# A change to a kernel

A Trainium2 kernel in Tile. Each change is traced through the code before it is run; then its result is given, and at the end why.

## The inputs

From the reference program:

~~~python
kernel_name = 'mk_adj_preln_d2_adj_512_3f3451'
def setup_inputs(seed: int = 0):
    np.random.seed(seed)
    _w = jnp.asarray
    def _rec_inputs():
        import jax
        import jax.numpy as jnp
        _gk = jax.random.key(seed)
        x = -0.0002928 + 1 * jax.random.normal(jax.random.fold_in(_gk, 1), (32, 512, 512), jnp.float32)
        _a = jax.random.bernoulli(jax.random.fold_in(_gk, 2), 0.0078125, (512, 512))
        _af = _a.astype(jnp.float32)
        adj = _af
        return x, adj
    x, adj = _rec_inputs()
    def _L0_gnn_setup():
        import jax, jax.numpy as jnp
        import numpy as np
        B, N, D, H = (4, 2048, 512, 8)
        HD = D // H
        key = jax.random.key(seed)
        ks = jax.random.split(key, 10)
        x = jax.random.normal(ks[0], (B, N, D), dtype=jnp.float32)
        adj = (jax.random.uniform(ks[1], (N, N)) < 0.1).astype(jnp.float32)
        s = 1.0 / np.sqrt(D)
        Wq = jax.random.normal(ks[2], (D, D), dtype=jnp.float32) * s
        Wk = jax.random.normal(ks[3], (D, D), dtype=jnp.float32) * s
        Wv = jax.random.normal(ks[4], (D, D), dtype=jnp.float32) * s
        Wo = jax.random.normal(ks[5], (D, D), dtype=jnp.float32) * s
        bq = jnp.zeros((D,), jnp.float32)
        bk = jnp.zeros((D,), jnp.float32)
        bv = jnp.zeros((D,), jnp.float32)
        bo = jnp.zeros((D,), jnp.float32)
        return {'x': x, 'adj': adj, 'Wq': Wq, 'bq': bq, 'Wk': Wk, 'bk': bk, 'Wv': Wv, 'bv': bv, 'Wo': Wo, 'bo': bo}
    _L0_gnn_all = _L0_gnn_setup()
    _L0_gnn_in = {k: v for k, v in _L0_gnn_all.items() if k in ('Wq', 'bq', 'Wk', 'bk', 'Wv', 'bv', 'Wo', 'bo', )}
    del _L0_gnn_all
    def _L1_gnn_setup():
        import jax, jax.numpy as jnp
        import numpy as np
        ALPHA = 0.2
        key = jax.random.key(seed)
        k0, k1, k2, k3 = jax.random.split(key, 4)
        B, N, C, F = (64, 1024, 512, 512)
        x = jax.random.normal(k0, (B, N, C), dtype=jnp.float32)
        W = jax.random.normal(k1, (C, F), dtype=jnp.float32) * (1.414 / np.sqrt(C + F))
        a = jax.random.normal(k2, (2 * F, 1), dtype=jnp.float32) * (1.414 / np.sqrt(2 * F + 1))
        beta = jnp.ones((1,), dtype=jnp.float32)
        mask = (jax.random.uniform(k3, (N, N)) < 0.3).astype(jnp.float32)
        return {'x': x, 'W': W, 'a': a, 'beta': beta, 'mask': mask}
    _L1_gnn_all = _L1_gnn_setup()
    _L1_gnn_in = {k: v for k, v in _L1_gnn_all.items() if k in ('W', 'a', 'beta', )}
    del _L1_gnn_all
    return {
        "x": x,
        "adj": adj,
        "L0_gnn_Wq": _L0_gnn_in["Wq"],
        "L0_gnn_bq": _L0_gnn_in["bq"],
        "L0_gnn_Wk": _L0_gnn_in["Wk"],
        "L0_gnn_bk": _L0_gnn_in["bk"],
        "L0_gnn_Wv": _L0_gnn_in["Wv"],
        "L0_gnn_bv": _L0_gnn_in["bv"],
        "L0_gnn_Wo": _L0_gnn_in["Wo"],
        "L0_gnn_bo": _L0_gnn_in["bo"],
        "L1_gnn_W": _L1_gnn_in["W"],
        "L1_gnn_a": _L1_gnn_in["a"],
        "L1_gnn_beta": _L1_gnn_in["beta"],
    }
~~~

## The kernel

This version passes the check below. Lines that stand in the diff are not repeated here, as marked.

~~~python
from contextlib import ExitStack
import concourse.bass as bass
import concourse.tile as tile
from concourse import mybir
from concourse.bass import ts
# ... lines 6 to 18 stand in the diff
def kernel_body(
    ctx: ExitStack,
    tc: tile.TileContext,
    x: bass.AP,
    adj: bass.AP,
    Wq: bass.AP,
    bq: bass.AP,
    Wk: bass.AP,
    bk: bass.AP,
    Wv: bass.AP,
    bv: bass.AP,
    Wo: bass.AP,
    bo: bass.AP,
    W: bass.AP,
    a: bass.AP,
    beta: bass.AP,
    out: bass.AP,
# ... lines 36 to 292 stand in the diff
]
_OUTS = [((32, 512, 512), "float32")]
def kernel(**inputs):
    import numpy as _np
    import concourse.bacc as _bacc
    import concourse.tile as _tile
    from concourse import mybir as _mybir
    from concourse.bass_utils import run_bass_kernel_spmd as _run
    nc = _bacc.Bacc("TRN2", target_bir_lowering=False, num_devices=1)
    arrays, args = {}, []
    for name in _INS:
        a = _np.ascontiguousarray(inputs[name])
        arrays[f"in_{name}_dram"] = a
        args.append(nc.dram_tensor(f"in_{name}_dram", a.shape, _mybir.dt.from_np(a.dtype), kind="ExternalInput").ap())
    for i, (shape, dtype) in enumerate(_OUTS):
        dt = _mybir.dt.from_np(_np.dtype(dtype))
        args.append(nc.dram_tensor(f"out_{i}_dram", shape, dt, kind="ExternalOutput").ap())
    with _tile.TileContext(nc) as tc:
        kernel_body(tc, *args)
    r = _run(nc, [arrays], core_ids=[0])
    got = tuple(r.results[0][f"out_{i}_dram"] for i in range(len(_OUTS)))
    return got[0]
~~~

## The check

Each version is built for the chip and then run in the instruction-level simulator with its race detector on. The run must end, and the outputs must be finite and agree with the reference within bounds. A version can fail by a data race, a semaphore race, a deadlock, NaN or inf, wrong values, a read of memory that it has not written, or a refusal by the build. The simulator fills memory that was never written with NaN and refuses most reads of bytes that still belong to an earlier tile. Tile gives a tile its slot at its first write; tiles of one tag take their slots in the order in which the code first writes them, while other ready work may be reordered; a deadlock over slots is found when the kernel is built.

## Change 1, to the kernel above

~~~diff
--- before.py
+++ after.py
@@ -6,13 +6,21 @@
 from concourse.masks import make_identity
 from concourse._compat import with_exitstack
 F32 = mybir.dt.float32
+BF16 = mybir.dt.bfloat16
+I32 = mybir.dt.int32
 AF = mybir.ActivationFunctionType
 ALU = mybir.AluOpType
+AX = mybir.AxisListType
+PE_ONLY = {mybir.EngineType.PE}
 P = 128
+HD = 64
 NEG = -1e9
 EPS = 1e-5
 ALPHA = 0.2
 BIG = 3.0e38
+LIM0 = 30.0
+LIM1 = 40.0
+GROUP = 8
 def bcast_rows(ap, n):
     return bass.AP(tensor=ap.tensor, offset=ap.offset, ap=[[0, P], [1, n]])
 @with_exitstack
@@ -36,257 +44,548 @@
 ):
     nc = tc.nc
     B, N, D = x.shape
-    HD = 64
     T = N // P
     C = D // P
-    NPAIR = D // (2 * HD)
+    NP = D // P
     const = ctx.enter_context(tc.tile_pool(name="const", bufs=1))
-    work = ctx.enter_context(tc.tile_pool(name="work", bufs=2))
-    psum = ctx.enter_context(tc.tile_pool(name="psum", bufs=2, space=bass.MemoryType.PSUM))
-    def load_x(b):
-        xt = work.tile([P, T, D], F32, name="x", tag="x", bufs=2)
-        nc.sync.dma_start(xt, x[b].rearrange("(t p) d -> p t d", p=P))
-        return xt
-    x_next = load_x(0)
+    def ctile(shape, name, dt=F32):
+        return const.tile(shape, dt, name=name, tag=name)
     def load_w(ap, name):
-        w = const.tile([P, C, D], F32, name=name, tag=name)
+        w = ctile([P, C, D], name)
         nc.scalar.dma_start(w, ap.rearrange("(c p) f -> p c f", p=P))
         return w
     wq, wk, wv = load_w(Wq, "wq"), load_w(Wk, "wk"), load_w(Wv, "wv")
-    adj_sb = const.tile([P, T, N], F32, name="adj_sb", tag="adj_sb")
-    nc.sync.dma_start(adj_sb, adj.rearrange("(t p) k -> p t k", p=P))
     wo, w1 = load_w(Wo, "wo"), load_w(W, "w1")
-    bq_c = const.tile([P, C], F32, name="bq_c", tag="bq_c")
-    bk_c = const.tile([P, C], F32, name="bk_c", tag="bk_c")
-    for dst, src in ((bq_c, bq), (bk_c, bk)):
+    bq_c, bk_c, bv_c = ctile([P, C], "bq_c"), ctile([P, C], "bk_c"), ctile([P, C], "bv_c")
+    for dst, src in ((bq_c, bq), (bk_c, bk), (bv_c, bv)):
         nc.gpsimd.dma_start(
             dst, bass.AP(tensor=src.tensor, offset=src.offset, ap=[[1, P], [P, C]]),
             allow_slow_non_contiguous=True,
         )
-    bv_b = const.tile([P, D], F32, name="bv_b", tag="bv_b")
-    nc.gpsimd.dma_start(bv_b, bcast_rows(bv, D))
-    bo_b = const.tile([P, D], F32, name="bo_b", tag="bo_b")
-    nc.gpsimd.dma_start(bo_b, bcast_rows(bo, D))
-    beta_b = const.tile([P, 1], F32, name="beta_b", tag="beta_b")
+    beta_b = ctile([P, 1], "beta_b")
     nc.gpsimd.dma_start(beta_b, bcast_rows(beta, 1))
-    a_b = []
-    for g in range(2):
-        r = work.tile([P, D], F32, name=f"a_{g}", tag="pr", bufs=16)
-        nc.gpsimd.dma_start(r, bass.AP(tensor=a.tensor, offset=a.offset + g * D, ap=[[0, P], [1, D]]))
-        a_b.append(r)
-    ident = const.tile([P, P], F32, name="ident", tag="ident")
+    ident = ctile([P, P], "ident")
     make_identity(nc, ident)
-    mhalf = const.tile([P, T], F32, name="mhalf", tag="mhalf")
+    ones = ctile([P, P], "ones")
+    nc.gpsimd.memset(ones, 1.0)
+    mhalf = ctile([P, T], "mhalf")
     nc.gpsimd.memset(mhalf, -0.5)
-    nmask = const.tile([P, T, N], F32, name="nmask", tag="nmask")
-    nc.vector.tensor_scalar(nmask, adj_sb, -1.0, 1.0, op0=ALU.mult, op1=ALU.add)
-    nc.vector.tensor_scalar_mul(nmask, nmask, NEG)
-    wa = const.tile([P, 2, C], F32, name="wa", tag="wa")
-    wa2 = const.tile([P, C, P], F32, name="wa2", tag="wa2")
-    for c in range(C):
+    adjT = ctile([P, T, N], "adjT", BF16)
+    nmT = ctile([P, T, N], "nmT", BF16)
+    edge8 = ctile([P, N], "edge8")
+    wa1_r, wa2_r = ctile([P, D], "wa1_r"), ctile([P, D], "wa2_r")
+    c_row = ctile([P, D], "c_row")
+    qm, km = ctile([P, C, N], "qm", BF16), ctile([P, C, N], "km", BF16)
+    bmax = ctile([P, N], "bmax")
+    smax = ctile([P, 2 * T], "smax")
+    bad = ctile([P, T], "bad")
+    kv = ctile([P, C, 32], "kv")
+    flag = ctile([1, 1], "flag", I32)
+    def row_bcast(psum, work, col, name):
+        dg = work.tile([P, T, P], F32, name="dg" + name, tag="dg", bufs=1)
+        nc.vector.tensor_tensor(
+            dg, ident.unsqueeze(1).to_broadcast([P, T, P]),
+            col.unsqueeze(2).to_broadcast([P, T, P]), op=ALU.mult,
+        )
+        p = psum.tile([P, N], F32, name="pb" + name, tag="mm")
+        nc.tensor.matmul(p, ones, dg.rearrange("p t n -> p (t n)"), start=True, stop=True)
+        return p
+    with tc.tile_pool(name="setup", bufs=1) as work, tc.tile_pool(
+        name="setup_psum", bufs=2, space=bass.MemoryType.PSUM
+    ) as psum:
+        adj_sb = work.tile([P, T, N], F32, name="adj_sb", tag="adj_sb")
+        nc.sync.dma_start(adj_sb, adj.rearrange("(t p) k -> p t k", p=P))
+        deg = work.tile([P, T], F32, name="deg", tag="deg")
+        nc.vector.tensor_reduce(deg, adj_sb, axis=AX.X, op=ALU.max)
+        e0 = work.tile([P, T], F32, name="e0", tag="e0")
+        nc.vector.tensor_scalar(e0, deg, 0.0, 1.0, op0=ALU.is_equal, op1=ALU.mult)
+        sq = work.tile([P, T, N], F32, name="sq", tag="sq")
+        nc.vector.scalar_tensor_tensor(sq, adj_sb, -1.0, adj_sb, op0=ALU.add, op1=ALU.mult)
+        nc.vector.tensor_reduce(bad, sq, axis=AX.X, op=ALU.max, apply_absolute_value=True)
+        pe0 = row_bcast(psum, work, e0, "e0")
+        e0_r = work.tile([P, N], F32, name="e0_r", tag="e0_r")
+        nc.scalar.copy(e0_r, pe0)
+        nc.vector.tensor_scalar(edge8, e0_r, -(HD ** -0.5), HD ** -0.5, op0=ALU.mult, op1=ALU.add)
+        for k in range(T):
+            p = psum.tile([P, N], F32, name=f"pa_{k}", tag="mm")
+            for t in range(T):
+                nc.tensor.transpose(p[:, ts(t, P)], adj_sb[:, t, ts(k, P)], ident)
+            nc.scalar.copy(adjT[:, k, :], p)
+            m = work.tile([P, N], F32, name=f"m_{k}", tag="m", bufs=2)
+            nc.vector.tensor_tensor(m, p, e0_r, op=ALU.max)
+            nc.vector.tensor_scalar(nmT[:, k, :], m, -NEG, NEG, op0=ALU.mult, op1=ALU.add)
+        wa = work.tile([P, 2, C], F32, name="wa", tag="wa")
         for g in range(2):
-            scr = work.tile([P, D], F32, name="scr", tag="ln", bufs=4)
-            nc.vector.tensor_tensor_reduce(
-                scr, w1[:, c, :], a_b[g], 1.0, 0.0,
-                op0=ALU.mult, op1=ALU.add, accum_out=wa[:, g, c : c + 1],
-            )
-        nc.vector.tensor_copy(wa2[:, c, :], wa[:, 1, c : c + 1].to_broadcast([P, P]))
-    def norm_relu_T(xs, b, layer):
-        u = f"{b}_{layer}"
-        mv = work.tile([P, T, 2], F32, name=f"mv_{u}", tag="mv")
+            ar = work.tile([P, D], F32, name=f"a_{g}", tag="ar", bufs=2)
+            nc.gpsimd.dma_start(ar, bass.AP(tensor=a.tensor, offset=a.offset + g * D, ap=[[0, P], [1, D]]))
+            for c in range(C):
+                scr = work.tile([P, D], F32, name=f"scr_{g}_{c}", tag="scr", bufs=2)
+                nc.vector.tensor_tensor_reduce(
+                    scr, w1[:, c, :], ar, 1.0, 0.0,
+                    op0=ALU.mult, op1=ALU.add, accum_out=wa[:, g, c : c + 1],
+                )
+        for g, dst in ((0, wa1_r), (1, wa2_r)):
+            p = row_bcast(psum, work, wa[:, g, :], f"wa{g}")
+            nc.scalar.copy(dst, p)
+        nc.gpsimd.dma_start(c_row, bcast_rows(bo, D))
+        p = psum.tile([P, D], F32, name="pc", tag="mm")
+        for c in range(C):
+            r = work.tile([P, P], F32, name=f"bvr_{c}", tag="bvr", bufs=2)
+            nc.vector.tensor_copy(r, bv_c[:, c : c + 1].to_broadcast([P, P]))
+            nc.tensor.matmul(p, r, wo[:, c, :], start=c == 0, stop=c == C - 1)
+        nc.vector.tensor_add(c_row, c_row, p)
+        nc.vector.memset(bmax, 0.0)
+        nc.vector.memset(smax, 0.0)
+        nc.vector.memset(kv, 0.0)
+    fast = ExitStack()
+    work = fast.enter_context(tc.tile_pool(name="work", bufs=2))
+    psum = fast.enter_context(tc.tile_pool(name="psum", bufs=2, space=bass.MemoryType.PSUM))
+    def wtile(shape, name, tag, bufs, dt=F32):
+        return work.tile(shape, dt, name=name, tag=tag, bufs=bufs)
+    def stats(src, t, u, mv, rstd):
+        st = wtile([P, 6], f"st_{u}_{t}", "st", 4)
+        nc.vector.bn_stats(st, src)
+        nc.vector.bn_aggr(mv, st)
+        nc.vector.tensor_scalar_add(rstd, mv[:, 1:2], EPS)
+        nc.gpsimd.tensor_tensor(rstd, rstd, mhalf[:, 0:1], op=ALU.pow)
+    def load(b):
+        xs = []
         for t in range(T):
-            st = work.tile([P, 6], F32, name=f"st_{u}_{t}", tag="st", bufs=4)
-            nc.vector.bn_stats(st, xs[t])
-            nc.vector.bn_aggr(mv[:, t, :], st)
-        rstd = work.tile([P, T], F32, name=f"rstd_{u}", tag="rstd")
-        nc.vector.tensor_scalar_add(rstd, mv[:, :, 1], EPS)
-        nc.gpsimd.tensor_tensor(rstd, rstd, mhalf, op=ALU.pow)
-        xn = []
+            r = wtile([P, D], f"x_{b}_{t}", "x", 5)
+            nc.sync.dma_start(r, x[b, ts(t, P), :])
+            xs.append(r)
+        return xs
+    def norm0(b, xs):
         for t in range(T):
-            n = work.tile([P, D], F32, name=f"xn_{u}_{t}", tag="ln", bufs=4)
+            mv = wtile([P, 2], f"mv0_{b}_{t}", "mv0", 4)
+            rstd = wtile([P, 1], f"rs0_{b}_{t}", "rs0", 4)
+            stats(xs[t], t, f"a{b}", mv, rstd)
             nc.vector.tensor_scalar(
-                n, xs[t], mv[:, t, 0:1], rstd[:, t : t + 1], op0=ALU.subtract, op1=ALU.mult
-            )
-            xn.append(n)
-        hT = []
-        for c in range(C):
-            p = psum.tile([P, N], F32, name=f"pn_{u}_{c}", tag="tr")
-            for t in range(T):
-                nc.tensor.transpose(p[:, ts(t, P)], xn[t][:, ts(c, P)], ident)
-            h = work.tile([P, N], F32, name=f"hT_{u}_{c}", tag="hT", bufs=4)
-            nc.scalar.activation(h, p, AF.Relu)
-            hT.append(h)
-        return hT
-    def tok_matmul(hT, w, t, name):
-        p = psum.tile([P, D], F32, name=name, tag="mm")
-        for c in range(C):
-            nc.tensor.matmul(p, hT[c][:, ts(t, P)], w[:, c, :], start=c == 0, stop=c == C - 1)
-        return p
-    def front(b, xt):
-        hT = norm_relu_T([xt[:, t, :] for t in range(T)], b, 0)
-        xb = []
+                xs[t], xs[t], mv[:, 0:1], rstd, op0=ALU.subtract, op1=ALU.mult
+            )
+    def turn(b, xs, hT, c):
+        p = psum.tile([P, N], F32, name=f"pn_{b}_{c}", tag="mm")
         for t in range(T):
-            r = work.tile([P, D], F32, name=f"xb_{b}_{t}", tag="xb", bufs=4)
-            nc.gpsimd.tensor_add(r, xt[:, t, :], bo_b)
-            xb.append(r)
-        qT, kT, v = [], [], []
+            nc.tensor.transpose(p[:, ts(t, P)], xs[t][:, ts(c, P)], ident)
+        h = wtile([P, N], f"hT_{b}_{c}", "T", 10)
+        nc.scalar.activation(h, p, AF.Relu)
+        hT.append(h)
+    def proj_q(b, hT, f, qT):
+        p = psum.tile([P, N], F32, name=f"pq_{b}_{f}", tag="mm")
+        for c in range(C):
+            nc.tensor.matmul(p, wq[:, c, ts(f, P)], hT[c], start=c == 0, stop=c == C - 1)
+        qf = wtile([P, N], f"qf_{b}_{f}", "qf", 2)
+        nc.scalar.activation(qf, p, AF.Identity, bias=bq_c[:, f : f + 1])
+        q = wtile([P, N], f"qT_{b}_{f}", "qT", 6)
+        nc.gpsimd.tensor_tensor(q, qf, edge8, op=ALU.mult)
+        bound(b, qm[:, f, :], qf)
+        qT.append(q)
+    def proj_k(b, hT, f, kT):
+        p = psum.tile([P, N], F32, name=f"pk_{b}_{f}", tag="mm")
+        for c in range(C):
+            nc.tensor.matmul(p, wk[:, c, ts(f, P)], hT[c], start=c == 0, stop=c == C - 1)
+        k = wtile([P, N], f"kT_{b}_{f}", "kT", 6)
+        nc.scalar.activation(k, p, AF.Identity, bias=bk_c[:, f : f + 1])
+        bound(b, km[:, f, :], k)
+        kT.append(k)
+    def bound(b, m, v):
+        if b % GROUP == 0:
+            nc.vector.tensor_scalar(m, v, 0.0, 1.0, op0=ALU.abs_max, op1=ALU.mult)
+        else:
+            nc.vector.scalar_tensor_tensor(m, v, 0.0, m, op0=ALU.abs_max, op1=ALU.max)
+    def bound_group(b):
+        kx = wtile([P, C], f"kx_{b}", "kx", 1)
+        nc.vector.tensor_reduce(kx, km, axis=AX.X, op=ALU.max)
+        nc.vector.tensor_copy(kv[:HD, :, 0:1], kx[:HD].unsqueeze(2))
+        nc.vector.tensor_copy(kv[HD:, :, 1:2], kx[HD:].unsqueeze(2))
+        p = psum.tile([P, N], F32, name=f"pbd_{b}", tag="mm")
         for f in range(C):
-            for w, bias, dst, nm in ((wq, bq_c, qT, "q"), (wk, bk_c, kT, "k")):
-                p = psum.tile([P, N], F32, name=f"p{nm}_{b}_{f}", tag="mm")
-                for c in range(C):
-                    nc.tensor.matmul(p, w[:, c, ts(f, P)], hT[c], start=c == 0, stop=c == C - 1)
-                s = work.tile([P, N], F32, name=f"{nm}T_{b}_{f}", tag=nm + "T", bufs=4)
-                if nm == "q":
-                    nc.vector.tensor_scalar(
-                        s, p, bias[:, f : f + 1], HD ** -0.5, op0=ALU.add, op1=ALU.mult
-                    )
-                else:
-                    nc.scalar.activation(s, p, AF.Identity, bias=bias[:, f : f + 1])
-                dst.append(s)
-        for t in range(T):
-            p = tok_matmul(hT, wv, t, f"pv_{b}_{t}")
-            s = work.tile([P, D], F32, name=f"v_{b}_{t}", tag="v", bufs=4)
-            nc.vector.tensor_add(s, p, bv_b)
-            v.append(s)
-        return xb, qT, kT, v
-    def scores(b, j, qT, kT):
-        nmax = work.tile([P, 2, T], F32, name=f"nmax_{b}_{j}", tag="nmax")
-        den = work.tile([P, 2, T], F32, name=f"den_{b}_{j}", tag="den")
-        rden = work.tile([P, 2, T], F32, name=f"rden_{b}_{j}", tag="rden")
-        pr = {}
-        for t in range(T):
-            ps = []
-            for s in range(2):
-                rows = slice(s * HD, (s + 1) * HD)
-                p = psum.tile([P, N], F32, name=f"ps_{b}_{j}_{t}_{s}", tag="s")
-                nc.tensor.matmul(p, qT[j][rows, ts(t, P)], kT[j][rows, :], start=True, stop=True)
-                ps.append(p)
-            for s in range(2):
-                e = work.tile([P, N], F32, name=f"pr_{b}_{j}_{t}_{s}", tag="pr", bufs=16)
-                nc.vector.tensor_tensor_reduce(
-                    e, ps[s], nmask[:, t, :], -1.0, BIG,
-                    op0=ALU.add, op1=ALU.min, accum_out=nmax[:, s, t : t + 1],
-                )
-                nc.scalar.activation(
-                    e, e, AF.Exp, bias=nmax[:, s, t : t + 1], scale=-1.0,
-                    accum_out=den[:, s, t : t + 1],
-                )
-                nc.vector.reciprocal(rden[:, s, t : t + 1], den[:, s, t : t + 1])
-                nc.gpsimd.tensor_scalar(
-                    e, e, rden[:, s, t : t + 1], 1.0, op0=ALU.mult, op1=ALU.mult
-                )
-                pr[s, t] = e
-        return pr
-    def transposed(tiles, k, name, bufs):
-        p = psum.tile([P, N], F32, name="p" + name, tag="tr")
-        for t in range(T):
-            nc.tensor.transpose(p[:, ts(t, P)], tiles[t][:, ts(k, P)], ident)
-        s = work.tile([P, N], F32, name=name, tag="prT", bufs=bufs)
-        if k % 2:
-            nc.vector.tensor_copy(s, p)
-        else:
-            nc.scalar.copy(s, p)
-        return s
-    def attend(b, j, pr, v):
+            q = wtile([P, N], f"qx_{b}_{f}", "qf", 2)
+            nc.vector.tensor_copy(q, qm[:, f, :])
+            nc.tensor.matmul(p[ts(f, 32), :], kv[:, f, :], q, start=True, stop=True)
+        nc.vector.tensor_tensor(bmax, bmax, p, op=ALU.max)
+    def proj_v(b, hT, t, v):
+        p = psum.tile([P, D], F32, name=f"pv_{b}_{t}", tag="mm")
+        for c in range(C):
+            nc.tensor.matmul(p, hT[c][:, ts(t, P)], wv[:, c, :], start=c == 0, stop=c == C - 1)
+        s = wtile([P, D], f"v_{b}_{t}", "v", 8)
+        nc.scalar.copy(s, p)
+        v.append(s)
+    def scores(b, j, k, st):
+        p = psum.tile([P, 2, N], F32, name=f"ps_{b}_{j}_{k}", tag="s")
+        for s in range(2):
+            rows = slice(s * HD, (s + 1) * HD)
+            nc.tensor.matmul(
+                p[:, s, :], st["kT"][j][rows, ts(k, P)], st["qT"][j][rows, :], start=True, stop=True
+            )
+        e = wtile([P, 2, N], f"e_{b}_{j}_{k}", "e", 6)
+        nc.vector.tensor_tensor(
+            e, p, nmT[:, k, :].unsqueeze(1).to_broadcast([P, 2, N]), op=ALU.add
+        )
+        nc.scalar.activation(e, e, AF.Exp)
+        st["e"][j].append(e)
+        if k == 1:
+            s = wtile([P, 2, N], f"es_{b}_{j}", "es", 1)
+            nc.gpsimd.tensor_tensor(s, st["e"][j][0], e, op=ALU.add)
+            st["es"] = s
+        elif k > 1:
+            nc.gpsimd.tensor_tensor(st["es"], st["es"], e, op=ALU.add)
+    def attend(b, j, st):
         po = psum.tile([P, N], F32, name=f"po_{b}_{j}", tag="o")
+        e, v = st["e"][j], st["v"]
         for k in range(T):
-            pT = [
-                transposed([pr[s, t] for t in range(T)], k, f"prT_{b}_{j}_{s}_{k}", 4)
-                for s in range(2)
-            ]
             for s in range(2):
                 nc.tensor.matmul(
                     po[s * HD : (s + 1) * HD, :],
                     v[k][:, (2 * j + s) * HD : (2 * j + s + 1) * HD],
-                    pT[s],
-                    start=k == 0,
-                    stop=k == T - 1,
-                )
-        o = work.tile([P, N], F32, name=f"oT_{b}_{j}", tag="oT", bufs=4)
+                    e[k][:, s, :], start=k == 0, stop=k == T - 1,
+                )
+        pd = psum.tile([P, N], F32, name=f"pd_{b}_{j}", tag="o")
+        for s in range(2):
+            nc.tensor.matmul(
+                pd[s * HD : (s + 1) * HD, :], ones[:, :HD], st["es"][:, s, :], start=True, stop=True
+            )
+        o = wtile([P, N], f"oT_{b}_{j}", "T", 10)
         nc.scalar.copy(o, po)
-        return o
-    def mid(b, xb, qT, kT, v):
-        oT = []
-        pr = scores(b, 0, qT, kT)
-        for j in range(NPAIR):
-            pr_next = scores(b, j + 1, qT, kT) if j + 1 < NPAIR else None
-            oT.append(attend(b, j, pr, v))
-            pr = pr_next
-        x1 = []
+        rd = wtile([P, N], f"rd_{b}_{j}", "rd", 1)
+        nc.vector.reciprocal(rd, pd)
+        nc.gpsimd.tensor_tensor(o, o, rd, op=ALU.mult)
+        st["oT"].append(o)
+    def residual(b, st):
+        st["x1"] = []
         for t in range(T):
-            p = tok_matmul(oT, wo, t, f"pw_{b}_{t}")
-            r = work.tile([P, D], F32, name=f"x1_{b}_{t}", tag="x1", bufs=4)
-            nc.vector.tensor_add(r, p, xb[t])
-            x1.append(r)
-        return x1
-    def back(b, x1):
-        hT = norm_relu_T(x1, b, 1)
-        ps2 = psum.tile([P, N], F32, name=f"ps2_{b}", tag="o")
-        for c in range(C):
-            nc.tensor.matmul(ps2, wa2[:, c, :], hT[c], start=c == 0, stop=c == C - 1)
-        ps1 = psum.tile([P, T], F32, name=f"ps1_{b}", tag="mm")
+            r = wtile([P, D], f"x1_{b}_{t}", "x1", 6)
+            nc.sync.dma_start(r, x[b, ts(t, P), :])
+            nc.gpsimd.tensor_tensor(r, r, c_row, op=ALU.add)
+            st["x1"].append(r)
+    def out_proj(b, t, st):
+        p = psum.tile([P, D], F32, name=f"pw_{b}_{t}", tag="mm")
+        for c in range(C):
+            nc.tensor.matmul(
+                p, st["oT"][c][:, ts(t, P)], wo[:, c, :], start=c == 0, stop=c == C - 1
+            )
+        x1 = st["x1"][t]
+        nc.vector.tensor_tensor(x1, p, x1, op=ALU.add)
+        mv = wtile([P, 2], f"mv1_{b}_{t}", "mv1", 4)
+        rstd = wtile([P, 1], f"rs1_{b}_{t}", "rs1", 4)
+        stats(x1, t, f"b{b}", mv, rstd)
+        nb = wtile([P, 1], f"nb_{b}_{t}", "nb", 4)
+        nc.vector.scalar_tensor_tensor(nb, mv[:, 0:1], -1.0, rstd, op0=ALU.mult, op1=ALU.mult)
+        hn = wtile([P, D], f"hn_{b}_{t}", "hn", 4)
+        nc.scalar.activation(hn, x1, AF.Relu, bias=nb, scale=rstd)
+        st["hn"].append(hn)
+        if t == 0:
+            st["s12"] = wtile([P, 2, T], f"s12_{b}", "s12", 2)
+        for g, r in ((0, wa1_r), (1, wa2_r)):
+            scr = wtile([P, D], f"scr_{b}_{t}_{g}", "y", 3)
+            nc.vector.tensor_tensor_reduce(
+                scr, hn, r, 1.0, 0.0, op0=ALU.mult, op1=ALU.add,
+                accum_out=st["s12"][:, g, t : t + 1],
+            )
+    def logits(b, st):
+        s12 = st["s12"]
+        nc.vector.scalar_tensor_tensor(
+            smax, s12.rearrange("p g t -> p (g t)"), 0.0, smax, op0=ALU.abs_max, op1=ALU.max
+        )
+        p = row_bcast(psum, work, s12[:, 0, :], f"s1_{b}")
+        for k in range(T):
+            z = wtile([P, N], f"at_{b}_{k}", "at", 4)
+            nc.vector.scalar_tensor_tensor(
+                z, p, s12[:, 1, k : k + 1], adjT[:, k, :], op0=ALU.add, op1=ALU.mult
+            )
+            nc.vector.scalar_tensor_tensor(z, z, ALPHA, z, op0=ALU.mult, op1=ALU.max)
+            nc.scalar.activation(z, z, AF.Exp)
+            st["at"].append(z)
+            if k == 1:
+                st["as"] = wtile([P, N], f"as_{b}", "as", 1)
+                nc.gpsimd.tensor_tensor(st["as"], st["at"][0], z, op=ALU.add)
+            elif k > 1:
+                nc.gpsimd.tensor_tensor(st["as"], st["as"], z, op=ALU.add)
+    def diagonal(b, st):
+        pd = psum.tile([P, T, HD], F32, name=f"pe_{b}", tag="mm")
         for t in range(T):
+            nc.tensor.matmul(pd[:, t, :], st["as"][:, ts(t, P)], ones[:, :HD], start=True, stop=True)
+        bd = wtile([P, T], f"bd_{b}", "bd", 2)
+        nc.vector.tensor_scalar(bd, pd[:, :, 0], beta_b, 1.0, op0=ALU.mult, op1=ALU.mult)
+        rd = wtile([P, T], f"rd1_{b}", "rd1", 2)
+        nc.vector.reciprocal(rd, pd[:, :, 0])
+        st["rd1"] = rd
+        for k in range(T):
+            d = st["at"][k][:, ts(k, P)]
+            nc.vector.scalar_tensor_tensor(d, ident, bd[:, k : k + 1], d, op0=ALU.mult, op1=ALU.add)
+    def gather(b, c, st):
+        p = psum.tile([P, N], F32, name=f"pg_{b}_{c}", tag="mm")
+        for k in range(T):
+            nc.tensor.matmul(
+                p, st["hn"][k][:, ts(c, P)], st["at"][k], start=k == 0, stop=k == T - 1
+            )
+        g = wtile([P, N], f"gT_{b}_{c}", "T", 10)
+        nc.scalar.copy(g, p)
+        st["gT"].append(g)
+    def final(b, t, st):
+        p = psum.tile([P, D], F32, name=f"py_{b}_{t}", tag="mm")
+        for c in range(C):
+            nc.tensor.matmul(
+                p, st["gT"][c][:, ts(t, P)], w1[:, c, :], start=c == 0, stop=c == C - 1
+            )
+        r = st["rd1"][:, t : t + 1]
+        y = wtile([P, D], f"y_{b}_{t}", "y", 3)
+        nc.scalar.activation(y, p, AF.Exp, scale=r)
+        nc.vector.tensor_scalar(y, y, 1.0, -1.0, op0=ALU.min, op1=ALU.add)
+        nc.vector.scalar_tensor_tensor(y, p, r, y, op0=ALU.mult, op1=ALU.max)
+        nc.gpsimd.tensor_tensor(y, y, st["x1"][t], op=ALU.add)
+        nc.sync.dma_start(out[b, ts(t, P), :], y)
+    states = {}
+    def new_state(b):
+        states[b] = {
+            "x": load(b), "hT": [], "qT": [], "kT": [], "v": [], "e": [[] for _ in range(NP)],
+            "oT": [], "hn": [], "at": [], "gT": [],
+        }
+    def front_groups(b):
+        s = states[b]
+        for f in range(C):
+            yield lambda f=f: proj_q(b, s["hT"], f, s["qT"])
+            yield lambda f=f: proj_k(b, s["hT"], f, s["kT"])
+        for t in range(T):
+            yield lambda t=t: proj_v(b, s["hT"], t, s["v"])
+    def dense(b):
+        nxt, prev = b + 1 if b + 1 < B else None, b - 1 if b >= 1 else None
+        front = list(front_groups(nxt)) if nxt is not None else [lambda: None] * 12
+        s = states.get(prev)
+        groups = front[:6]
+        if prev is not None:
+            groups += [lambda t=t: out_proj(prev, t, s) for t in range(T)]
+        groups += front[6:8]
+        if nxt is not None and (nxt % GROUP == GROUP - 1 or nxt == B - 1):
+            groups[-1] = lambda g=groups[-1]: (g(), bound_group(nxt))
+        if b + 2 < B:
+            groups += [lambda: (new_state(b + 2), norm0(b + 2, states[b + 2]["x"]))]
+        if prev is not None:
+            groups += [lambda: logits(prev, s)]
+        groups += front[8:]
+        if prev is not None:
+            groups += [lambda: diagonal(prev, s)]
+            groups += [lambda c=c: gather(prev, c, s) for c in range(C)]
+            groups += [lambda t=t: final(prev, t, s) for t in range(T)]
+        return groups
+    def attention(b):
+        s, units = states.get(b), []
+        for j in range(NP):
+            if s is not None:
+                units.append(lambda j=j: (scores(b, j, 0, s), scores(b, j, 1, s)))
+            if j or b - 1 in states:
+                units.append(
+                    (lambda j=j: attend(b, j - 1, s)) if j
+                    else (lambda: attend(b - 1, NP - 1, states[b - 1]))
+                )
+            if s is None:
+                break
+            units.append(lambda j=j: (scores(b, j, 2, s), scores(b, j, 3, s)))
+        return units
+    with tc.manual_schedule(engines=PE_ONLY):
+        new_state(0)
+        norm0(0, states[0]["x"])
+        for c in range(C):
+            turn(0, states[0]["x"], states[0]["hT"], c)
+        if B > 1:
+            new_state(1)
+            norm0(1, states[1]["x"])
+        for g in front_groups(0):
+            g()
+        for b in range(B + 1):
+            if b + 1 < B:
+                for c in range(C):
+                    turn(b + 1, states[b + 1]["x"], states[b + 1]["hT"], c)
+            units, groups = attention(b), dense(b)
+            if b >= 1:
+                residual(b - 1, states[b - 1])
+            n, done = len(units), 0
+            for i, u in enumerate(units):
+                u()
+                upto = len(groups) * (i + 1) // n
+                for g in groups[done:upto]:
+                    g()
+                done = upto
+            states.pop(b - 1, None)
+    fast.close()
+    with tc.tile_pool(name="judge", bufs=1) as work, tc.tile_pool(
+        name="judge_psum", bufs=1, space=bass.MemoryType.PSUM
+    ) as psum:
+        m = work.tile([P, 4], F32, name="m", tag="m")
+        nc.vector.tensor_reduce(m[:, 0:1], bmax, axis=AX.X, op=ALU.max)
+        nc.vector.tensor_reduce(
+            m[:, 1:3], smax.rearrange("p (g t) -> p g t", g=2), axis=AX.X, op=ALU.max
+        )
+        nc.vector.tensor_reduce(m[:, 3:4], bad, axis=AX.X, op=ALU.max)
+        mT = psum.tile([4, P], F32, name="mT", tag="mT")
+        nc.tensor.transpose(mT, m, ident)
+        r = work.tile([4, 1], F32, name="r", tag="r")
+        nc.vector.tensor_reduce(r, mT, axis=AX.X, op=ALU.max)
+        rT = psum.tile([1, 4], F32, name="rT", tag="rT")
+        nc.tensor.transpose(rT, r, ident[:4, :4])
+        q = work.tile([1, 4], F32, name="q", tag="q")
+        nc.vector.tensor_copy(q, rT)
+        nc.vector.tensor_scalar(q[:, 0:1], q[:, 0:1], LIM0 / HD ** -0.5, 1.0, op0=ALU.is_gt, op1=ALU.mult)
+        nc.vector.tensor_add(q[:, 1:2], q[:, 1:2], q[:, 2:3])
+        nc.vector.tensor_scalar(q[:, 1:2], q[:, 1:2], LIM1, 1.0, op0=ALU.is_gt, op1=ALU.mult)
+        nc.vector.tensor_scalar(q[:, 3:4], q[:, 3:4], 0.0, 1.0, op0=ALU.is_gt, op1=ALU.mult)
+        nc.vector.tensor_add(q[:, 0:1], q[:, 0:1], q[:, 1:2])
+        nc.vector.tensor_add(q[:, 0:1], q[:, 0:1], q[:, 3:4])
+        nc.vector.tensor_copy(flag, q[:, 0:1])
+    again = nc.values_load(flag[0:1, 0:1], min_val=0, max_val=3,
+                           skip_runtime_bounds_check_because="a sum of three comparisons")
+    with tc.If(again > 0):
+        general_path(
+            tc, x, adj, out, beta_b, ident, mhalf, (wq, wk, wv, wo, w1),
+            (bq_c, bk_c), (bv, bo, a),
+        )
+def general_path(tc, x, adj, out, beta_b, ident, mhalf, weights, cols, rows):
+    nc = tc.nc
+    B, N, D = x.shape
+    T = N // P
+    C = D // P
+    wq, wk, wv, wo, w1 = weights
+    bq_c, bk_c = cols
+    with ExitStack() as ctx:
+        work = ctx.enter_context(tc.tile_pool(name="gwork", bufs=1))
+        psum = ctx.enter_context(tc.tile_pool(name="gpsum", bufs=1, space=bass.MemoryType.PSUM))
+        def wt(shape, name):
+            return work.tile(shape, F32, name="g_" + name, tag="g_" + name)
+        def pt(shape, name):
+            return psum.tile(shape, F32, name="g_" + name, tag="g_p" + name[:2])
+        bv_b, bo_b = wt([P, D], "bv"), wt([P, D], "bo")
+        nc.sync.dma_start(bv_b, bcast_rows(rows[0], D))
+        nc.sync.dma_start(bo_b, bcast_rows(rows[1], D))
+        adj_sb, nmask = wt([P, T, N], "adj"), wt([P, T, N], "nmask")
+        nc.sync.dma_start(adj_sb, adj.rearrange("(t p) k -> p t k", p=P))
+        nc.vector.tensor_scalar(nmask, adj_sb, -1.0, 1.0, op0=ALU.mult, op1=ALU.add)
+        nc.vector.tensor_scalar_mul(nmask, nmask, NEG)
+        wa, wa2 = wt([P, 2, C], "wa"), wt([P, C, P], "wa2")
+        scr = wt([P, D], "scr")
+        for g in range(2):
+            ar = wt([P, D], f"ar{g}")
+            nc.sync.dma_start(ar, bass.AP(tensor=rows[2].tensor, offset=rows[2].offset + g * D, ap=[[0, P], [1, D]]))
             for c in range(C):
-                nc.tensor.matmul(
-                    ps1[:, t : t + 1], hT[c][:, ts(t, P)], wa[:, 0, c : c + 1],
-                    start=c == 0, stop=c == C - 1,
-                )
-        s1 = work.tile([P, T], F32, name=f"s1_{b}", tag="s1")
-        nc.vector.tensor_copy(s1, ps1)
-        h, bh = [], []
-        for t in range(T):
-            p = tok_matmul(hT, w1, t, f"ph_{b}_{t}")
-            s = work.tile([P, D], F32, name=f"h_{b}_{t}", tag="h", bufs=4)
-            nc.scalar.copy(s, p)
-            m = work.tile([P, D], F32, name=f"bh_{b}_{t}", tag="bh", bufs=4)
-            nc.gpsimd.tensor_scalar(m, s, beta_b, 1.0, op0=ALU.mult, op1=ALU.mult)
-            h.append(s)
-            bh.append(m)
-        mx = work.tile([P, T], F32, name=f"mx_{b}", tag="mx")
-        den = work.tile([P, T], F32, name=f"den1_{b}", tag="den1")
-        rden = work.tile([P, T], F32, name=f"rden1_{b}", tag="rden1")
-        at = []
-        for t in range(T):
-            e = work.tile([P, N], F32, name=f"at_{b}_{t}", tag="pr", bufs=16)
-            nc.scalar.activation(e, ps2, AF.Identity, bias=s1[:, t : t + 1])
-            nc.vector.scalar_tensor_tensor(e, e, ALPHA, e, op0=ALU.mult, op1=ALU.max)
-            nc.vector.tensor_tensor_reduce(
-                e, e, adj_sb[:, t, :], 1.0, -BIG,
-                op0=ALU.mult, op1=ALU.max, accum_out=mx[:, t : t + 1],
-            )
-            nc.vector.tensor_scalar_mul(mx[:, t : t + 1], mx[:, t : t + 1], -1.0)
-            nc.scalar.activation(
-                e, e, AF.Exp, bias=mx[:, t : t + 1], accum_out=den[:, t : t + 1]
-            )
-            nc.vector.reciprocal(rden[:, t : t + 1], den[:, t : t + 1])
-            at.append(e)
-        aT = [transposed(at, k, f"atT_{b}_{k}", 4) for k in range(T)]
-        for t in range(T):
-            p = psum.tile([P, D], F32, name=f"pp_{b}_{t}", tag="mm")
+                nc.vector.tensor_tensor_reduce(
+                    scr, w1[:, c, :], ar, 1.0, 0.0,
+                    op0=ALU.mult, op1=ALU.add, accum_out=wa[:, g, c : c + 1],
+                )
+        for c in range(C):
+            nc.vector.tensor_copy(wa2[:, c, :], wa[:, 1, c : c + 1].to_broadcast([P, P]))
+        xt, xn, hT = wt([P, T, D], "x"), wt([P, T, D], "xn"), wt([P, C, N], "hT")
+        qT, kT, v = wt([P, C, N], "qT"), wt([P, C, N], "kT"), wt([P, T, D], "v")
+        pr, prT, oT = wt([P, T, N], "pr"), wt([P, T, N], "prT"), wt([P, C, N], "oT")
+        mv, rstd, st = wt([P, T, 2], "mv"), wt([P, T], "rstd"), wt([P, 6], "st")
+        mx, den, s1 = wt([P, T], "mx"), wt([P, T], "den"), wt([P, T], "s1")
+        def norm_relu_T():
+            for t in range(T):
+                nc.vector.bn_stats(st, xt[:, t, :])
+                nc.vector.bn_aggr(mv[:, t, :], st)
+            nc.vector.tensor_scalar_add(rstd, mv[:, :, 1], EPS)
+            nc.gpsimd.tensor_tensor(rstd, rstd, mhalf, op=ALU.pow)
+            for t in range(T):
+                nc.vector.tensor_scalar(
+                    xn[:, t, :], xt[:, t, :], mv[:, t, 0:1], rstd[:, t : t + 1],
+                    op0=ALU.subtract, op1=ALU.mult,
+                )
+            turned(xn, hT, AF.Relu)
+        def turned(src, dst, func):
             for k in range(T):
-                nc.tensor.matmul(p, aT[k][:, ts(t, P)], h[k], start=k == 0, stop=k == T - 1)
-            y = work.tile([P, D], F32, name=f"y_{b}_{t}", tag="y")
-            nc.vector.scalar_tensor_tensor(
-                y, p, rden[:, t : t + 1], bh[t], op0=ALU.mult, op1=ALU.add
-            )
-            m = work.tile([P, D], F32, name=f"m_{b}_{t}", tag="m")
-            nc.vector.tensor_scalar_min(m, y, 0.0)
-            nc.scalar.activation(m, m, AF.Exp)
-            nc.vector.scalar_tensor_tensor(y, y, 0.0, x1[t], op0=ALU.max, op1=ALU.add)
-            nc.vector.scalar_tensor_tensor(y, m, -1.0, y, op0=ALU.add, op1=ALU.add)
-            nc.sync.dma_start(out[b, ts(t, P), :], y)
-    xt = x_next
-    if B > 1:
-        x_next = load_x(1)
-    f = front(0, xt)
-    for b in range(B):
-        x1 = mid(b, *f)
-        if b + 1 < B:
-            xt = x_next
-            if b + 2 < B:
-                x_next = load_x(b + 2)
-            f = front(b + 1, xt)
-        back(b, x1)
+                p = pt([P, N], "tr")
+                for t in range(T):
+                    nc.tensor.transpose(p[:, ts(t, P)], src[:, t, ts(k, P)], ident)
+                nc.scalar.activation(dst[:, k, :], p, func)
+        def tok(lhs, w, t):
+            p = pt([P, D], "mm")
+            for c in range(C):
+                nc.tensor.matmul(p, lhs[:, c, ts(t, P)], w[:, c, :], start=c == 0, stop=c == C - 1)
+            return p
+        with tc.For_i(0, B, 1) as b:
+            xb = x[bass.ds(b, 1)].rearrange("o (t p) d -> p (o t) d", p=P)
+            nc.sync.dma_start(xt, xb)
+            norm_relu_T()
+            for f in range(C):
+                for w, bias, dst in ((wq, bq_c, qT), (wk, bk_c, kT)):
+                    p = pt([P, N], "mm")
+                    for c in range(C):
+                        nc.tensor.matmul(p, w[:, c, ts(f, P)], hT[:, c, :], start=c == 0, stop=c == C - 1)
+                    scale = HD ** -0.5 if dst is qT else 1.0
+                    nc.vector.tensor_scalar(
+                        dst[:, f, :], p, bias[:, f : f + 1], scale, op0=ALU.add, op1=ALU.mult
+                    )
+            for t in range(T):
+                p = tok(hT, wv, t)
+                nc.vector.tensor_add(v[:, t, :], p, bv_b)
+            for h in range(D // HD):
+                j, s = divmod(h, 2)
+                head = slice(s * HD, (s + 1) * HD)
+                for t in range(T):
+                    p = pt([P, N], "sc")
+                    nc.tensor.matmul(p, qT[head, j, ts(t, P)], kT[head, j, :], start=True, stop=True)
+                    nc.vector.tensor_tensor_reduce(
+                        pr[:, t, :], p, nmask[:, t, :], -1.0, BIG,
+                        op0=ALU.add, op1=ALU.min, accum_out=mx[:, t : t + 1],
+                    )
+                    nc.scalar.activation(
+                        pr[:, t, :], pr[:, t, :], AF.Exp, bias=mx[:, t : t + 1], scale=-1.0,
+                        accum_out=den[:, t : t + 1],
+                    )
+                    nc.vector.reciprocal(den[:, t : t + 1], den[:, t : t + 1])
+                    nc.vector.tensor_scalar(
+                        pr[:, t, :], pr[:, t, :], den[:, t : t + 1], 1.0, op0=ALU.mult, op1=ALU.mult
+                    )
+                turned(pr, prT, AF.Copy)
+                p = pt([P, N], "o")
+                for k in range(T):
+                    nc.tensor.matmul(
+                        p[head, :], v[:, k, ts(h, HD)], prT[:, k, :], start=k == 0, stop=k == T - 1
+                    )
+                nc.scalar.copy(oT[head, j, :], p[head, :])
+            for t in range(T):
+                p = tok(oT, wo, t)
+                nc.vector.tensor_add(xt[:, t, :], xt[:, t, :], bo_b)
+                nc.vector.tensor_add(xt[:, t, :], p, xt[:, t, :])
+            norm_relu_T()
+            ps2 = pt([P, N], "s2")
+            for c in range(C):
+                nc.tensor.matmul(ps2, wa2[:, c, :], hT[:, c, :], start=c == 0, stop=c == C - 1)
+            for t in range(T):
+                p = pt([P, 1], "sc")
+                for c in range(C):
+                    nc.tensor.matmul(p, hT[:, c, ts(t, P)], wa[:, 0, c : c + 1], start=c == 0, stop=c == C - 1)
+                nc.vector.tensor_copy(s1[:, t : t + 1], p)
+            for t in range(T):
+                e = pr[:, t, :]
+                nc.scalar.activation(e, ps2, AF.Identity, bias=s1[:, t : t + 1])
+                nc.vector.scalar_tensor_tensor(e, e, ALPHA, e, op0=ALU.mult, op1=ALU.max)
+                nc.vector.tensor_tensor_reduce(
+                    e, e, adj_sb[:, t, :], 1.0, -BIG,
+                    op0=ALU.mult, op1=ALU.max, accum_out=mx[:, t : t + 1],
+                )
+                nc.vector.tensor_scalar_mul(mx[:, t : t + 1], mx[:, t : t + 1], -1.0)
+                nc.scalar.activation(
+                    e, e, AF.Exp, bias=mx[:, t : t + 1], accum_out=den[:, t : t + 1]
+                )
+                nc.vector.reciprocal(den[:, t : t + 1], den[:, t : t + 1])
+                p = tok(hT, w1, t)
+                nc.scalar.copy(v[:, t, :], p)
+            turned(pr, prT, AF.Copy)
+            for t in range(T):
+                p = pt([P, D], "o")
+                for k in range(T):
+                    nc.tensor.matmul(p, prT[:, k, ts(t, P)], v[:, k, :], start=k == 0, stop=k == T - 1)
+                nc.vector.tensor_scalar(
+                    xn[:, t, :], v[:, t, :], beta_b, 1.0, op0=ALU.mult, op1=ALU.mult
+                )
+                y = xn[:, t, :]
+                nc.vector.scalar_tensor_tensor(
+                    y, p, den[:, t : t + 1], y, op0=ALU.mult, op1=ALU.add
+                )
+                nc.vector.tensor_scalar_min(scr, y, 0.0)
+                nc.scalar.activation(scr, scr, AF.Exp)
+                nc.vector.scalar_tensor_tensor(y, y, 0.0, xt[:, t, :], op0=ALU.max, op1=ALU.add)
+                nc.vector.scalar_tensor_tensor(y, scr, -1.0, y, op0=ALU.add, op1=ALU.add)
+            nc.sync.dma_start(out[bass.ds(b, 1)].rearrange("o (t p) d -> p (o t) d", p=P), xn)
 _INS = [
     "x", "adj", "L0_gnn_Wq", "L0_gnn_bq", "L0_gnn_Wk", "L0_gnn_bk", "L0_gnn_Wv", "L0_gnn_bv",
     "L0_gnn_Wo", "L0_gnn_bo", "L1_gnn_W", "L1_gnn_a", "L1_gnn_beta",
~~~

### Trace

1. The diff in order.
   - Constants: BF16, I32, AX, PE_ONLY, HD, LIM0, LIM1 and GROUP are added.
   - `const` pool: adj_sb, nmask, bv_b, bo_b and wa2 leave. ones, adjT, nmT, edge8, wa1_r, wa2_r, c_row, qm, km, bmax, smax, bad, kv and flag enter.
   - `row_bcast` is new. It uses tag "dg" in SBUF and "mm" in PSUM.
   - A scoped "setup" pool holds the mask and row preparation.
   - The "work" pool is rewritten: x 5, T 10, qT 6, kT 6, v 8, e 6, es 1, x1 6 and others. PSUM tags become mm, s and o, two buffers each.
   - Softmax drops its max. Scores are made transposed, and denominators come from `es` through a matmul with ones.
   - The main loop is hand-ordered on TensorE by `attention` and `dense`.
   - A "judge" pool computes a flag, and `general_path` runs under `tc.If`.

2. PSUM banks in the fast part. "mm" is [P,512] F32, 2048 B, one bank, times 2 = 2. "s" is [P,2,512], two banks, times 2 = 4. "o" takes one bank, times 2 = 2. The sum is 8 of 8. Setup uses 2, judge 2, and general_path 5 (tr, mm, sc, o, s2), each in its own scope. PSUM fits.

3. Accumulation groups. In `attend` the two s groups write partitions 0-63 and 64-127 of one bank. The Trainium skill's PSUM page says first_mm clears only the quadrants that its matmul writes, so these two groups do not disturb each other. `bound_group` writes one quadrant per f, with M = 32. `diagonal` puts four complete single matmuls in one bank, and nothing accumulates afterwards. Closed.

4. `row_bcast`: ones.T @ diag gives p[m,(t,n)] = col[n,t], which is the row for token or feature t*128+n. adjT rows come from transposes of adj_sb. Row e0 is 1 where a node has no edge, so nmT becomes 0 there. These values are right.

5. "T" slots at b = 1. There are 12 units and 27 groups, so groups finished after each unit are 2, 4, 6, 9, 11, 13, 15, 18, 20, 22, 24, 27. `attend(0,3)` is unit 1, and out_proj starts at group 6, after unit 3. When `attend(1,0)` runs (unit 4), hT(2) holds 4 slots, oT(0) at most 4 and oT(1,0) one: 9 of 10. At `attend(1,2)` (unit 10) hT(2) is done, so oT(1) and gT(0) need at most 7. No slot cycle appears here.

6. "e" has 6 slots. Four tiles of j-1 and two of j precede `attend(b, j-1)`, which frees four before `scores(b, j, 2)`. That is exactly enough. "x" has 5: turn(b+1) is issued before `new_state(b+2)`, so its slots are freed earlier on TensorE.

7. Does `es` belong to the right j? `scores(b,j,1)` does `st["es"] = s`. The unit order is `scores(b, j, 0, s), scores(b, j, 1, s)` and then `attend(b, j - 1, s)`. The lambdas run in that order. For j = 1, the dictionary already names es_0_1 when `attend(0,0)` writes `st["es"][:, s, :]` into its matmul. So heads of pair 0 are divided by a sum for pair 1 over key tiles 0 and 1 only. The same happens for pairs 1 and 2. Pair 3 is read in the next iteration and is right, because state b is not touched again.

8. What values does step 7 give? Adjacency density is 1/128, about 4 neighbours per row over 512. About e^-2, some 13%, of rows have none in keys 0-255, and most of those have one above. There exp(score - 1e9) is 0 for all 256 keys, so the partial sum is 0. `nc.vector.reciprocal(rd, pd)` then gives inf, and `o * rd` is non-finite. If the kernel runs, this shows as inf or NaN in the first batch.

9. Does the kernel build? SBUF has to be added in bytes, small tiles padded to 32 B.
   - const: five weights 40960; bq_c, bk_c, bv_c 96; beta 32; ident and ones 1024; mhalf 32; adjT and nmT 8192; edge8 2048; wa1_r, wa2_r, c_row 6144; qm and km 8192; bmax 2048; smax and bad 64; kv 512; flag 32. Sum 69376.
   - work in units of 2048 B: x 5, T 10, qf 2, qT 6, kT 6, v 8, e 12, es 2, rd 1, x1 6, hn 4, y 3, at 4, as 1, dg 1. That is 71 units, 145408.
   - work small: st 128, mv0 and rs0 256, kx 32, mv1, rs1 and nb 384, s12 64, bd and rd1 128. Sum 992.
   - Total 69376 + 145408 + 992 = 215776 B.

10. The limit: the SBUF page of the Trainium skill gives 224 KiB active less 16 KiB of descriptor scratch, about 208 KiB, which is 212992 B. The total is 2784 B above it. Can the pools fail to be live together? `const` is entered on ctx for the whole kernel, and `fast` enters "work" with all its tags until `fast.close()`. The setup pool is closed before that, so it is not in the sum. Every listed tag is written in the main loop, so none drops out.

11. Cross-check with the version before. Its const is 64160, its work 147456 plus 704 of small tiles: 212320 B, which is 672 B below 212992. The limit therefore agrees with the passing code. Without `es` (4096) the new total would be 211680 and would fit; with it the pool overflows.

12. Remaining places. gwork is near 102 KiB on top of const and opens after the fast pools close, so it fits. GpSimd operands (`edge8`, es, o, rd, x1) are all SBUF. The flag is copied to I32 before `values_load`.

13. Weighing. Two faults stand. The work pool together with const asks for 215776 B against about 212992 B, and this is met while the kernel is built. The `es` mix-up would give zero denominators and inf, but only in a run. The build comes first, so a refusal for SBUF space is the likely result; if the allocator has a little more room than about 208 KiB, non-finite values are expected instead.

Verdict before the run: the build refuses it (chance of passing: 3 in 100).

### Result

The version was refused by the build.

~~~text
ValueError: Not enough space for pool "work" with 142.96875 kb per partition, max_allocated=0 in MemoryType.SB. There was 140.09375 kb per partition left
  Pool allocated at kernel.py:141
  line 610, in kernel: kernel_body(tc, *args)
~~~

## Trying a fix

Steps 9 to 11 found this overflow: pool "work" asks 142.96875 kb, the 146400 B counted there, against 140.09375 kb left. Two 2048 B units less in tag "x1" suffice. Step 7's `st["es"]` fault can be cured by starting the sums after `attend`, at k == 2.

~~~diff
--- before.py
+++ after.py
@@ -225,9 +225,9 @@
         nc.scalar.activation(e, e, AF.Exp)
         st["e"][j].append(e)
-        if k == 1:
+        if k == 2:
             s = wtile([P, 2, N], f"es_{b}_{j}", "es", 1)
-            nc.gpsimd.tensor_tensor(s, st["e"][j][0], e, op=ALU.add)
+            nc.gpsimd.tensor_tensor(s, st["e"][j][0], st["e"][j][1], op=ALU.add)
             st["es"] = s
-        elif k > 1:
+        if k > 1:
             nc.gpsimd.tensor_tensor(st["es"], st["es"], e, op=ALU.add)
     def attend(b, j, st):
@@ -255,5 +255,5 @@
         st["x1"] = []
         for t in range(T):
-            r = wtile([P, D], f"x1_{b}_{t}", "x1", 6)
+            r = wtile([P, D], f"x1_{b}_{t}", "x1", 4)
             nc.sync.dma_start(r, x[b, ts(t, P), :])
             nc.gpsimd.tensor_tensor(r, r, c_row, op=ALU.add)
~~~

The pool falls to 142304 B against 143456 B left. Four x1 tiles live from `residual` to `final`, inside one iteration, so four slots suffice. Each `es` is now first written after the preceding `attend` has read its predecessor, so one slot holds and each pair gets its own full sum. The risk is a slot deadlock among tags such as qT, or an untried part of the judge or `general_path`. Chance of passing: 80 in 100.

The patched version was refused by the build.

~~~text
DOES NOT COMPILE: (TensorScalarPtr: I-332)Source Kernel "kernel:"File "kernel.py",line 193 [INTERNAL_ERROR] [NCC_IXCG864] ISA check failed
 6# 0x000055EBD4C3E59B in bin/walrus_driver
[cut]
~~~

### A second try, on top of the first

The first try cured the SBUF overflow: the pools now place, and another fault shows that it hid. The message, cut after a stack, gives a TensorScalarPtr, I-332, at line 193 as failing the ISA check. Pool "work" stands at line 141; counting on from there, line 193 is the `tensor_scalar` in `bound` with `op0=ALU.abs_max, op1=ALU.mult`. Two-operation `tensor_scalar` calls with mult, add or is_equal stand earlier, also with a bf16 output, so likely `ALU.abs_max` is what is refused. The change added it here, in the `else` branch and on `smax` in `logits`. A repair must supply the same absolute maxima from accepted operations: max(-v, v) by mult and max, the form already used with ALPHA, at all three places.

~~~diff
--- before.py
+++ after.py
@@ -191,7 +191,8 @@
     def bound(b, m, v):
         if b % GROUP == 0:
-            nc.vector.tensor_scalar(m, v, 0.0, 1.0, op0=ALU.abs_max, op1=ALU.mult)
+            nc.vector.scalar_tensor_tensor(m, v, -1.0, v, op0=ALU.mult, op1=ALU.max)
         else:
-            nc.vector.scalar_tensor_tensor(m, v, 0.0, m, op0=ALU.abs_max, op1=ALU.max)
+            for sign in (-1.0, 1.0):
+                nc.vector.scalar_tensor_tensor(m, v, sign, m, op0=ALU.mult, op1=ALU.max)
     def bound_group(b):
         kx = wtile([P, C], f"kx_{b}", "kx", 1)
@@ -285,7 +286,7 @@
     def logits(b, st):
         s12 = st["s12"]
-        nc.vector.scalar_tensor_tensor(
-            smax, s12.rearrange("p g t -> p (g t)"), 0.0, smax, op0=ALU.abs_max, op1=ALU.max
-        )
+        sf = s12.rearrange("p g t -> p (g t)")
+        for sign in (-1.0, 1.0):
+            nc.vector.scalar_tensor_tensor(smax, sf, sign, smax, op0=ALU.mult, op1=ALU.max)
         p = row_bcast(psum, work, s12[:, 0, :], f"s1_{b}")
         for k in range(T):
~~~

No `abs_max` is left, and each replacement is a multiply and a max in place, as in the earlier kernel's ALPHA line. The running maxima keep their values, since v and -v are both taken in. No tile is added, so pool "work" stays at 142304 B. The risk is a further refusal behind this one, such as an operation in the judge, or wrong values on first execution. Chance of passing: 71 in 100.

The patched version passed the check.

The pass confirms that the pools fit, that the build accepts the instructions and that the outputs agree in the simulator; the patched version was not run on a chip. The patch cures the faults. It gives up two `x1` slots and moves the first `es` add from k == 1 to k == 2; the number of adds stays the same. No run tested the `es` hunk or either `scalar_tensor_tensor` use of `abs_max` alone. "in place" is false for the first branch of `bound`, which reads `v` and writes `m`.

## Why change 1 failed

The pools that are open together must fit in a partition. `const` stays open for the whole kernel, and `fast` enters `work` with every tag's buffers; the setup pool is closed by then. The shortfall was 2944 B, and the patched `work` leaves 1152 B. The limit comes from the build, with sizes from the code; the SBUF page's roughly 208 KiB predicts it closely. The old kernel's pools took 212320 B, below the 212832 B implied here.

A second rule showed behind it: an instruction must also pass the ISA check of its operations. The build refused the `tensor_scalar` with `abs_max` and mult; with all three uses written as mult and max, the version builds. That does not show whether `abs_max` is refused in every form. The old kernel used no `abs_max`.

On a chip. The build refuses this version, so no program exists and nothing reaches a chip.

The trace in hindsight. The forecast of a refusal was right. Steps 9 and 10 decided it.

Step 10's 2784 B holds against the page's approximate 212992 B; against the room in the build's message the excess is 2944 B. Printed `const` tiles sum to 69376 B, and with the 143456 B left that makes 212832. The other 160 B are not explained by the printed lines.

Step 12, "near 102 KiB", is false: the `gwork` tiles sum to 102624 B, about 100.2 KiB. Step 1's list for the `const` pool is incomplete: `wa` also leaves it and `bv_c` also enters it, which step 9 does count.

Step 13, "Two faults stand", missed a third, the `abs_max` refusal; no step looked at it. The result settles the doubt about allocator room in step 13. Its alternative, "non-finite values are expected instead", is false: with enough room the build would still have refused the `tensor_scalar` in `bound`, so nothing would have run. The `es` fault of steps 7 and 8 is real in the code, but no run showed it. The patched version first assigns `st["es"]` for a pair at k == 2, after `attend` has read the sum of the pair before.

To carry over. When a rewrite adds tags or raises buffer counts near the SBUF limit, multiply every tag by its buffers and add the pools open together in bytes. Treat the page's roughly 208 KiB as approximate, since here the room was 160 B smaller by the printed tiles. Check too each operation that the rewrite uses for the first time, since a refusal for space can hide later ones.
